# A change to a kernel

A Trainium2 kernel in raw Bass for eight cores. Each change is traced through the code before it is run; then its result is given, and at the end why.

## The inputs

From the reference program:

~~~python
kernel_name = 'mk_recurrent_d1_jaxref_2048_f9881f'
def setup_inputs(seed: int = 0):
    np.random.seed(seed)
    _w = jnp.asarray
    def _L0_attn_setup():
        import jax, jax.numpy as jnp
        import numpy as np
        H = 16
        KVH = 4
        D = 128
        HID = 2048
        EPS = 1e-06
        GROUPS = H // KVH
        def elu_plus_one(x):
            return jax.nn.elu(x) + 1.0
        def _repeat_kv(x, b, s):
            x = x.reshape(b, s, KVH, 1, D)
            x = jnp.broadcast_to(x, (b, s, KVH, GROUPS, D))
            return x.reshape(b, s, H * D)
        def _split_heads(x, b, s, nh):
            return x.reshape(b, s, nh, D).transpose(0, 2, 1, 3)
        key = jax.random.key(seed)
        ks = jax.random.split(key, 8)
        s = 0.02
        return {'hidden_states': jax.random.normal(ks[0], (2, 4096, HID), jnp.float32), 'Wq': jax.random.normal(ks[1], (H * D, HID), jnp.float32) * s, 'bq': jnp.zeros((H * D,), jnp.float32), 'Wk': jax.random.normal(ks[2], (KVH * D, HID), jnp.float32) * s, 'bk': jnp.zeros((KVH * D,), jnp.float32), 'Wv': jax.random.normal(ks[3], (KVH * D, HID), jnp.float32) * s, 'bv': jnp.zeros((KVH * D,), jnp.float32), 'Wo': jax.random.normal(ks[4], (HID, H * D), jnp.float32) * s}
    _L0_attn_in = _L0_attn_setup()
    def _L0_ffn_setup():
        import jax, jax.numpy as jnp
        import numpy as np
        @jax.custom_vjp
        def ste_sign(x):
            return jnp.sign(x)
        def _ste_fwd(x):
            return (jnp.sign(x), None)
        def _ste_bwd(_, g):
            return (g,)
        ste_sign.defvjp(_ste_fwd, _ste_bwd)
        D_MODEL = 2048
        D_HIDDEN = 8192
        key = jax.random.key(seed)
        k_x, k_up, k_dn = jax.random.split(key, 3)
        x = jax.random.normal(k_x, (2, 2048, D_MODEL), dtype=jnp.float32)
        up_weight = jax.random.normal(k_up, (D_HIDDEN, D_MODEL), dtype=jnp.float32) * 0.02
        down_weight = jax.random.normal(k_dn, (D_MODEL, D_HIDDEN), dtype=jnp.float32) * 0.02
        up_scale = jnp.ones((D_HIDDEN,), dtype=jnp.float32)
        down_scale = jnp.ones((D_MODEL,), dtype=jnp.float32)
        output_scale = jnp.ones((1,), dtype=jnp.float32)
        return {'x': x, 'up_weight': up_weight, 'down_weight': down_weight, 'up_scale': up_scale, 'down_scale': down_scale, 'output_scale': output_scale}
    _L0_ffn_in = _L0_ffn_setup()
    _d = {
        "L0_attn_hidden_states": _L0_attn_in["hidden_states"],
        "L0_attn_Wq": _L0_attn_in["Wq"],
        "L0_attn_bq": _L0_attn_in["bq"],
        "L0_attn_Wk": _L0_attn_in["Wk"],
        "L0_attn_bk": _L0_attn_in["bk"],
        "L0_attn_Wv": _L0_attn_in["Wv"],
        "L0_attn_bv": _L0_attn_in["bv"],
        "L0_attn_Wo": _L0_attn_in["Wo"],
        "L0_ffn_up_weight": _L0_ffn_in["up_weight"],
        "L0_ffn_down_weight": _L0_ffn_in["down_weight"],
        "L0_ffn_up_scale": _L0_ffn_in["up_scale"],
        "L0_ffn_down_scale": _L0_ffn_in["down_scale"],
        "L0_ffn_output_scale": _L0_ffn_in["output_scale"],
    }
    _x0 = _d["L0_attn_hidden_states"]
    _d["L0_attn_hidden_states"] = jax.random.normal(jax.random.fold_in(jax.random.key(seed), 1), (4, 4096, 2048), dtype=_x0.dtype)
    del _x0
    return _d
~~~

## The kernel

This version passes the check below.

~~~python
import numpy as np
from contextlib import ExitStack
import concourse.bass as bass
import concourse.mybir as mybir
from concourse.bass_utils import run_bass_kernel_spmd
F32 = mybir.dt.float32
BF16 = mybir.dt.bfloat16
AF = mybir.ActivationFunctionType
ALU = mybir.AluOpType
B, S, DM, H, KVH, DH = 4, 4096, 2048, 16, 4, 8192
KD = KVH * 128
DC = DM // 128
HC = DH // 128
G = H // KVH
T = S // 2
CT = 1024
NCH = T // CT
NSUB = S // 128
NOWN = T // 128
NG = DM // 512
TB = CT // 512
TT = CT // 128
NW = 6
NR = 4
UNITS = H + HC + HC
U0 = H
D0 = H + HC
NP = DM // 512
JQ = HC // 4
KB32 = 32768
def is_signed(u):
    return U0 <= u < UNITS
def is_query(u):
    return u % UNITS < U0
def query_loads(u):
    return sum(1 for v in range(u % NW, u + 1, NW) if is_query(v))
def sign_loads(u):
    return sum(1 for v in range(u % NW, u + 1, NW) if not is_query(v) and not is_signed(v))
def sign_stores(u):
    return sum(1 for v in range(u % NW, u + 1, NW) if is_signed(v))
def build():
    nc = bass.Bass("TRN2", target_bir_lowering=False)
    def ext(name, shape, kind="ExternalInput", dt=F32):
        return nc.dram_tensor(name, shape, dt, kind=kind)
    x_own = ext("x_own", [T, DM])
    x_oth = ext("x_oth", [T, DM])
    wq_pre = ext("wq_pre", [H, 128, DM])
    wo_pre = ext("wo_pre", [NP, 128, H * 512])
    up_pre = ext("up_pre", [HC, 128, DM])
    dn_pre = ext("dn_pre", [HC, 128, DM])
    wk_cm = ext("wk_cm", [128, DC * KD])
    wv_cm = ext("wv_cm", [128, DC * KD])
    bq_d = ext("bq_t", [128, H])
    bk_d = ext("bk_r", [1, KD])
    bv_d = ext("bv_r", [1, KD])
    us_d = ext("us_t", [128, HC])
    ds_d = ext("ds_r", [1, DM])
    os_d = ext("os_r", [1, 1])
    y_d = ext("y", [T, DM], "ExternalOutput")
    sgnS = ext("sgnS", [2 * HC, 128, DM], "Internal", BF16)
    xnS = ext("xnS", [128, DC * CT], "Internal", BF16)
    sS = ext("sS", [T // 128, NP, 128, 512], "Internal", BF16)
    with ExitStack() as top:
        def sem(name):
            return top.enter_context(nc.semaphore(name))
        def sb(name, shape, dt):
            return top.enter_context(nc.sbuf_tensor(name, shape, dt))
        ident = sb("ident", [128, 128], BF16)
        kvb = sb("kvb", [128, KD], BF16)
        ksbc = sb("ksbc", [128, KVH * 128], BF16)
        ksf = sb("ksf", [128, KVH], F32)
        ones_b = sb("ones_b", [128, 128], BF16)
        ceps5 = sb("ceps5", [128, 1], F32)
        ceps6 = sb("ceps6", [128, 1], F32)
        bq_t = sb("bq_tb", [128, H], F32)
        usc = sb("uscb", [128, HC], F32)
        os_bc = sb("os_bc", [128, 1], F32)
        bn24 = [sb(f"bn24_{i}", [128, 6 * NG], F32) for i in range(4)]
        mv = [sb(f"mv{i}", [128, 2], F32) for i in range(4)]
        lnv = [sb(f"lnv{i}", [128, 1], F32) for i in range(4)]
        rstd = [sb(f"rstd{i}", [128, 1], F32) for i in range(4)]
        negmr = [sb(f"negmr{i}", [128, 1], F32) for i in range(4)]
        wring = [sb(f"wring{i}", [128, DM], BF16) for i in range(NW)]
        raw_slab = sb("raw_slab", [128, NR * DM], BF16)
        big = sb("big", [128, 5 * KB32 // 2], BF16)
        def part(slab, byte0, nbytes, dt):
            piece = slab[:, byte0 // 2:(byte0 + nbytes) // 2]
            return piece if dt == BF16 else piece.bitcast(dt)
        def blk(k, byte0, nbytes, dt):
            return part(big, k * KB32 + byte0, nbytes, dt)
        raw = [part(raw_slab, i * 4096, 4096, BF16) for i in range(NR)]
        kb = [part(raw_slab, i * 2048, 2048, F32) for i in range(2)]
        ke = [part(raw_slab, 4096 + i * 2048, 2048, F32) for i in range(2)]
        sk_t = [part(raw_slab, 8192 + i * 1024, 1024, BF16) for i in range(2)]
        v_t = [part(raw_slab, 10240 + i * 1024, 1024, BF16) for i in range(2)]
        bk_bc = part(raw_slab, 12288, 2048, F32)
        bv_bc = part(raw_slab, 14336, 2048, F32)
        x_t = [blk(0, i * 8192, 8192, F32) for i in range(4)]
        xn_tm = [blk(1, i * 4096, 4096, BF16) for i in range(4)]
        xo = [blk(1, 16384 + i * 4096, 4096, BF16) for i in range(4)]
        wkb = blk(2, 0, 16384, BF16)
        wvb = blk(2, 16384, 16384, BF16)
        xn_first = blk(4, 0, KB32, BF16)
        xn_second_tmp = blk(3, 0, KB32, BF16)
        xn_second = blk(0, 0, KB32, BF16)
        xnT = [xn_first, xn_second]
        attn_t = blk(2, 0, KB32, BF16)
        wo_sl = [blk(3, i * 16384, 16384, BF16) for i in range(2)]
        e_q = [blk(1, i * 2048, 2048, F32) for i in range(4)]
        r_q = [blk(1, 8192 + i * 2048, 2048, F32) for i in range(4)]
        sq_t = [blk(1, 16384 + i * 1024, 1024, BF16) for i in range(4)]
        lnn = [blk(1, 20480 + i * 2048, 2048, F32) for i in range(2)]
        rec = [blk(1, 24576 + i * 2048, 2048, F32) for i in range(2)]
        s_st = [blk(1, 28672 + i * 1024, 1024, BF16) for i in range(4)]
        HBLK = [[0, 1, 2, 3], [4, 1, 2, 3]]
        def hid(c, j):
            return blk(HBLK[c][j // 16], (j % 16) * 2048, 2048, BF16)
        EBLK = [4, 0]
        dsb = [[blk(EBLK[c], i * 2048, 2048, F32) for i in range(2)] for c in range(2)]
        tb = [[blk(EBLK[c], 4096 + i * 2048, 2048, F32) for i in range(8)] for c in range(2)]
        s_ld = [[blk(EBLK[c], 20480 + i * 1024, 1024, BF16) for i in range(4)] for c in range(2)]
        x_ld = [[blk(EBLK[c], 24576 + i * 2048, 2048, F32) for i in range(4)] for c in range(2)]
        s_ld2 = [part(raw_slab, i * 1024, 1024, BF16) for i in range(4)]
        x_ld2 = [part(raw_slab, 4096 + i * 2048, 2048, F32) for i in range(4)]
        def gate_bufs(c, half):
            if c == 1 and half == 1:
                return s_ld2, x_ld2
            return s_ld[c], x_ld[c]
        with ExitStack() as pa:
            ps_tr = [pa.enter_context(nc.psum_tensor(f"ps_tr{i}", [128, DM], BF16))
                     for i in range(2)]
            ps_k = pa.enter_context(nc.psum_tensor("ps_k", [128, 512], F32))
            ps_v = pa.enter_context(nc.psum_tensor("ps_v", [128, 512], F32))
            ps_kv = pa.enter_context(nc.psum_tensor("ps_kv", [128, KD], F32))
            ps_ks = pa.enter_context(nc.psum_tensor("ps_ks", [128, KVH], F32))
        PS = [top.enter_context(nc.psum_tensor(f"psc{i}", [128, 512], F32)) for i in range(8)]
        RING = [PS[0:4], PS[4:8]]
        AUX = [PS[4:8], PS[0:4]]
        smalls_in = sem("smalls_in")
        ident_s = sem("ident_s")
        ones_s = sem("ones_s")
        wk_in = [sem(f"wk_in{i}") for i in range(4)]
        wv_in = [sem(f"wv_in{i}") for i in range(4)]
        x_in = [sem(f"x_in{i}") for i in range(4)]
        stats = sem("stats")
        aggr = sem("aggr")
        lnv_s = sem("lnv_s")
        rstd_s = sem("rstd_s")
        negmr_s = sem("negmr_s")
        xn_s = sem("xn_s")
        tr_s = sem("tr_s")
        fm_s = sem("fm_s")
        kps_s = sem("kps_s")
        vps_s = sem("vps_s")
        kb_s = sem("kb_s")
        kneg_s = sem("kneg_s")
        ke_s = sem("ke_s")
        sk_s = sem("sk_s")
        vt_s = sem("vt_s")
        kv_s = sem("kv_s")
        ksf_s = sem("ksf_s")
        kvb_s = sem("kvb_s")
        xn_out = sem("xn_out")
        xn_back = sem("xn_back")
        w_in = [sem(f"w_in{i}") for i in range(NW)]
        sg_in = [sem(f"sg_in{i}") for i in range(NW)]
        w_out = [sem(f"w_out{i}") for i in range(NW)]
        raw_in = [sem(f"raw_in{i}") for i in range(NR)]
        sgn_s = sem("sgn_s")
        unit_s = sem("unit_s")
        eq_s = sem("eq_s")
        rq_s = sem("rq_s")
        sq_s = sem("sq_s")
        nps_s = sem("nps_s")
        pm_s = sem("pm_s")
        lnn_s = sem("lnn_s")
        rec_s = sem("rec_s")
        attn_s = sem("attn_s")
        wo_in = [sem(f"wo_in{i}") for i in range(2)]
        wops_s = sem("wops_s")
        wev_s = sem("wev_s")
        s_out = [sem(f"s_out{i}") for i in range(4)]
        relu_s = sem("relu_s")
        dna_s = sem("dna_s")
        dsb_in = [sem(f"dsb_in{i}") for i in range(2)]
        s_in = [sem(f"s_in{i}") for i in range(4)]
        xr_in = [sem(f"xr_in{i}") for i in range(4)]
        tmul_s = sem("tmul_s")
        silu_s = sem("silu_s")
        gs_s = sem("gs_s")
        yadd_s = sem("yadd_s")
        y_out = [sem(f"y_out{i}") for i in range(8)]
        def xn_dst(st):
            if st < TT:
                return xn_first.rearrange("p (d t) -> p d t", d=DC)[:, :, st * 128:(st + 1) * 128]
            if st < NOWN:
                k = st - TT
                return xn_second_tmp.rearrange(
                    "p (d t) -> p d t", d=DC)[:, :, k * 128:(k + 1) * 128]
            return xo[st % 4].rearrange("p (d t) -> p d t", d=DC)
        def slot_free(e, u):
            if u >= NW:
                e.wait_ge(unit_s, u - NW + 1)
                if is_signed(u - NW):
                    e.wait_ge(w_out[u % NW], 16 * sign_stores(u - NW))
        def tensor_program(e):
            def transposes(st):
                e.wait_ge(xn_s, st + 1)
                if st == 0:
                    e.wait_ge(ident_s, 2)
                if st >= 2:
                    e.wait_ge(fm_s, st - 1)
                for dc in range(DC):
                    mm = e.transpose(ps_tr[st % 2][:, dc * 128:(dc + 1) * 128],
                                     xn_tm[st % 4][:, dc * 128:(dc + 1) * 128], ident[:])
                mm.then_inc(tr_s, 1)
            def kv_sum(st):
                p = st % 2
                e.wait_ge(sk_s, st + 1)
                e.wait_ge(vt_s, st + 1)
                if st == 0:
                    e.wait_ge(ones_s, 3)
                for kh in range(KVH):
                    first = st == 0 and kh == 0
                    final = st == NSUB - 1 and kh == KVH - 1
                    cols = slice(kh * 128, (kh + 1) * 128)
                    e.matmul(ps_kv[:, cols], sk_t[p][:, cols], v_t[p][:, cols],
                             start=first, stop=final, skip_group_check=True)
                    mm = e.matmul(ps_ks[:, kh:kh + 1], sk_t[p][:, cols], ones_b[:, 0:1],
                                  start=first, stop=final, skip_group_check=True)
                mm.then_inc(kv_s, 1)
            transposes(0)
            for st in range(NSUB):
                if st + 1 < NSUB:
                    transposes(st + 1)
                xd = xn_dst(st)
                e.wait_ge(fm_s, st + 1)
                if st >= 1:
                    e.wait_ge(kb_s, st)
                for dc in range(DC):
                    if st == 0 and dc % 4 == 0:
                        e.wait_ge(wk_in[dc // 4], 16)
                    mm = e.matmul(ps_k[:, :], xd[:, dc, :], wkb[:, dc * KD:(dc + 1) * KD],
                                  start=(dc == 0), stop=(dc == DC - 1))
                mm.then_inc(kps_s, 1)
                if st >= 1:
                    e.wait_ge(vt_s, st)
                for dc in range(DC):
                    if st == 0 and dc % 4 == 0:
                        e.wait_ge(wv_in[dc // 4], 16)
                    mm = e.matmul(ps_v[:, :], xd[:, dc, :], wvb[:, dc * KD:(dc + 1) * KD],
                                  start=(dc == 0), stop=(dc == DC - 1))
                mm.then_inc(vps_s, 1)
                if st >= 1:
                    kv_sum(st - 1)
            def weights_ready(c, u):
                g = c * UNITS + u
                if is_signed(g):
                    e.wait_ge(sgn_s, u - U0 + 1)
                elif is_query(g):
                    e.wait_ge(w_in[g % NW], 16 * query_loads(g))
                else:
                    e.wait_ge(sg_in[g % NW], 16 * sign_loads(g))
            def ring_unit(c, u):
                g = c * UNITS + u
                weights_ready(c, u)
                if u == 0 and c == 1:
                    e.wait_ge(xn_back, 16)
                if u < 2:
                    if c == 0:
                        e.wait_ge(fm_s, NSUB)
                    else:
                        e.wait_ge(tmul_s, 28)
                elif u - 2 < H:
                    e.wait_ge(rq_s, 2 * (c * H + u - 1))
                    e.wait_ge(eq_s, 2 * (c * H + u - 1))
                else:
                    e.wait_ge(relu_s, 2 * (c * HC + u - 1 - U0))
                for dc in range(DC):
                    for b in range(TB):
                        mm = e.matmul(RING[c][(u % 2) * 2 + b][:, :],
                                      wring[g % NW][:, dc * 128:(dc + 1) * 128],
                                      xnT[c][:, dc * CT + b * 512:dc * CT + (b + 1) * 512],
                                      start=(dc == 0), stop=(dc == DC - 1))
                mm.then_inc(unit_s, 1)
            def attn_tail(c, f):
                n = c * H + f
                kh = f // G
                cols = slice(kh * 128, (kh + 1) * 128)
                if f == 0 and c == 0:
                    e.wait_ge(kvb_s, 5)
                    e.wait_ge(kb_s, NSUB)
                    e.wait_ge(vt_s, NSUB)
                elif f == 0:
                    e.wait_ge(tmul_s, 32)
                for b in range(TB):
                    e.wait_ge(sq_s, 2 * n + b + 1)
                    if f >= 1:
                        e.wait_ge(lnn_s, 2 * (n - 1) + b + 1)
                    e.matmul(AUX[c][2 + b][:, :], ksbc[:, cols], sq_t[(f % 2) * 2 + b],
                             start=True, stop=True).then_inc(nps_s, 1)
                for b in range(TB):
                    if f >= 1:
                        e.wait_ge(attn_s, 2 * (n - 1) + b + 1)
                    e.matmul(AUX[c][b][:, :], kvb[:, cols], sq_t[(f % 2) * 2 + b],
                             start=True, stop=True).then_inc(pm_s, 1)
            def down_half(c, q, half):
                g = c * UNITS + D0 + q
                p, jq = q // JQ, q % JQ
                banks = AUX[c] if half == 0 else RING[c]
                if half == 0:
                    weights_ready(c, D0 + q)
                if p == 0:
                    e.wait_ge(relu_s, 2 * (c * HC + 4 * jq + 4))
                if jq == 0:
                    if p >= 1:
                        e.wait_ge(tmul_s, c * 32 + (p - 1) * 8 + half * 4 + 4)
                    elif half == 0:
                        e.wait_ge(wev_s, 32 * (c + 1))
                    else:
                        e.wait_ge(relu_s, 2 * HC * (c + 1))
                for jj in range(4):
                    j = jq * 4 + jj
                    h = hid(c, j)
                    for t in range(4):
                        col = (half * 4 + t) * 128
                        mm = e.matmul(banks[t][:, :], h[:, col:col + 128],
                                      wring[g % NW][:, jj * 512:(jj + 1) * 512],
                                      start=(j == 0), stop=(j == HC - 1))
                if half == 1:
                    mm.then_inc(unit_s, 1)
                elif jq == JQ - 1:
                    mm.then_inc(dna_s, 1)
            for c in range(NCH):
                for f in range(H):
                    ring_unit(c, f)
                    if c == 0 and f == 0:
                        kv_sum(NSUB - 1)
                    if f >= 1:
                        attn_tail(c, f - 1)
                ring_unit(c, U0)
                attn_tail(c, H - 1)
                ring_unit(c, U0 + 1)
                for nb in range(NP):
                    e.wait_ge(wo_in[nb % 2], 16 * (c * 2 + nb // 2 + 1))
                    for t in range(TT):
                        m = nb * TT + t
                        if m == 0:
                            e.wait_ge(attn_s, 2 * H * (c + 1))
                            e.wait_ge(lnn_s, 2 * H * (c + 1))
                        elif m >= 4:
                            e.wait_ge(wev_s, c * 32 + m - 3)
                        for h in range(H):
                            mm = e.matmul(AUX[c][m % 4][:, :],
                                          attn_t[:, h * CT + t * 128:h * CT + (t + 1) * 128],
                                          wo_sl[nb % 2][:, h * 512:(h + 1) * 512],
                                          start=(h == 0), stop=(h == H - 1))
                        mm.then_inc(wops_s, 1)
                for u in range(U0 + 2, D0):
                    ring_unit(c, u)
                for q in range(HC):
                    down_half(c, q, 0)
                    if q >= 1:
                        down_half(c, q - 1, 1)
                down_half(c, HC - 1, 1)
        def vector_program(e):
            def ln_stats(st):
                sl = st % 4
                e.wait_ge(x_in[sl], 16 * (st // 4 + 1))
                if st >= 4:
                    e.wait_ge(negmr_s, st - 3)
                    e.wait_ge(lnv_s, st - 3)
                for g in range(NG):
                    e.bn_stats(bn24[sl][:, g * 6:(g + 1) * 6],
                               x_t[sl][:, g * 512:(g + 1) * 512]).then_inc(stats, 1)
                e.wait_ge(stats, NG * (st + 1))
                e.bn_aggr(mv[sl][:], bn24[sl][:]).then_inc(aggr, 1)
            def ln_shift(st):
                sl = st % 4
                e.wait_ge(rstd_s, st + 1)
                if st >= 4:
                    e.wait_ge(xn_s, st - 3)
                e.scalar_tensor_tensor(negmr[sl][:], mv[sl][:, 0:1], -1.0, rstd[sl][:],
                                       ALU.mult, ALU.mult).then_inc(negmr_s, 1)
            def to_features(st):
                e.wait_ge(tr_s, st + 1)
                if st >= NOWN + 4:
                    e.wait_ge(vps_s, st - 3)
                e.tensor_copy(xn_dst(st), ps_tr[st % 2][:, :].rearrange(
                    "p (d t) -> p d t", d=DC)).then_inc(fm_s, 1)
            e.memset(ones_b[:], 1.0).then_inc(ones_s, 1)
            e.memset(ceps5[:], 1e-5).then_inc(ones_s, 1)
            e.memset(ceps6[:], 1e-6).then_inc(ones_s, 1)
            for st in range(3):
                ln_stats(st)
                ln_shift(st)
            to_features(0)
            for st in range(NSUB):
                p = st % 2
                if st + 1 < NSUB:
                    to_features(st + 1)
                if st + 3 < NSUB:
                    ln_stats(st + 3)
                e.wait_ge(kps_s, st + 1)
                if st == 0:
                    e.wait_ge(smalls_in, 16 * 5)
                if st >= 2:
                    e.wait_ge(sk_s, st - 1)
                e.tensor_tensor(kb[p], ps_k[:, :], bk_bc, ALU.add).then_inc(kb_s, 1)
                e.wait_ge(kb_s, st + 1)
                e.tensor_scalar_min(ke[p], kb[p], 0.0).then_inc(kneg_s, 1)
                if st + 3 < NSUB:
                    ln_shift(st + 3)
                e.wait_ge(ke_s, st + 1)
                if st >= 2:
                    e.wait_ge(kv_s, st - 1)
                e.scalar_tensor_tensor(sk_t[p], kb[p], 0.0, ke[p],
                                       ALU.max, ALU.add).then_inc(sk_s, 1)
                e.wait_ge(vps_s, st + 1)
                e.tensor_tensor(v_t[p], ps_v[:, :], bv_bc, ALU.add).then_inc(vt_s, 1)
            def q_act(c, f):
                n = c * H + f
                e.wait_ge(unit_s, c * UNITS + f + 1)
                for b in range(TB):
                    i = (f % 2) * 2 + b
                    if f >= 2:
                        e.wait_ge(sq_s, 2 * (n - 2) + b + 1)
                    if b == 1:
                        e.wait_ge(eq_s, 2 * n + 1)
                    e.tensor_scalar(r_q[i], RING[c][i][:, :], bq_t[:, f:f + 1], 0.0,
                                    ALU.add, ALU.max).then_inc(rq_s, 1)
                for b in range(TB):
                    i = (f % 2) * 2 + b
                    e.wait_ge(eq_s, 2 * n + 2 - b)
                    e.wait_ge(rq_s, 2 * n + b + 1)
                    if f >= 2:
                        e.wait_ge(pm_s, 2 * (n - 2) + b + 1)
                    e.scalar_tensor_tensor(sq_t[i], e_q[i], 1.0, r_q[i],
                                           ALU.min, ALU.add).then_inc(sq_s, 1)
            def attn_scale(c, f):
                n = c * H + f
                for b in range(TB):
                    e.wait_ge(rec_s, 2 * n + b + 1)
                    e.wait_ge(pm_s, 2 * n + b + 1)
                    e.tensor_tensor(attn_t[:, f * CT + b * 512:f * CT + (b + 1) * 512],
                                    AUX[c][b][:, :], rec[b], ALU.mult).then_inc(attn_s, 1)
            def relu(c, u):
                j = u - U0
                e.wait_ge(unit_s, c * UNITS + u + 1)
                if c == 1 and j == 0:
                    for k in range(8):
                        e.wait_ge(y_out[k], 16 * NP)
                if j == 16:
                    for k in range(4):
                        e.wait_ge(s_out[k], 16 * 8 * (c + 1))
                for b in range(TB):
                    e.tensor_scalar(hid(c, j)[:, b * 512:(b + 1) * 512],
                                    RING[c][(u % 2) * 2 + b][:, :], usc[:, j:j + 1], 0.0,
                                    ALU.mult, ALU.max).then_inc(relu_s, 1)
            def gate(c, p, half):
                grp = (c * NP + p) * 2 + half
                banks = AUX[c] if half == 0 else RING[c]
                if half == 0:
                    e.wait_ge(dna_s, c * NP + p + 1)
                    e.wait_ge(dsb_in[p % 2], 16 * (c * 2 + p // 2 + 1))
                else:
                    e.wait_ge(unit_s, c * UNITS + D0 + (p + 1) * JQ)
                for t in range(4):
                    k = half * 4 + t
                    if c * NP + p >= 1:
                        e.wait_ge(y_out[k], 16 * (c * NP + p))
                    e.tensor_tensor(tb[c][k], banks[t][:, :], dsb[c][p % 2],
                                    ALU.mult).then_inc(tmul_s, 1)
                for t in range(4):
                    k = half * 4 + t
                    e.wait_ge(silu_s, grp * 4 + t + 1)
                    e.wait_ge(s_in[t], 16 * (grp + 1))
                    e.tensor_tensor(tb[c][k], tb[c][k], gate_bufs(c, half)[0][t],
                                    ALU.mult).then_inc(gs_s, 1)
                for t in range(4):
                    k = half * 4 + t
                    e.wait_ge(gs_s, grp * 4 + t + 1)
                    e.wait_ge(xr_in[t], 16 * (grp + 1))
                    e.tensor_tensor(tb[c][k], tb[c][k], gate_bufs(c, half)[1][t],
                                    ALU.add).then_inc(yadd_s, 1)
            for c in range(NCH):
                for f in range(H):
                    q_act(c, f)
                    if c == 0 and f == 0:
                        e.wait_ge(kv_s, NSUB)
                        e.tensor_copy(kvb[:], ps_kv[:, :]).then_inc(kvb_s, 1)
                        e.tensor_copy(ksf[:], ps_ks[:, :]).then_inc(ksf_s, 1)
                        e.wait_ge(ksf_s, 1)
                        for kh in range(KVH):
                            e.tensor_scalar(ksbc[:, kh * 128:(kh + 1) * 128], ones_b[:],
                                            ksf[:, kh:kh + 1], None,
                                            ALU.mult).then_inc(kvb_s, 1)
                    if f >= 1:
                        attn_scale(c, f - 1)
                relu(c, U0)
                attn_scale(c, H - 1)
                for u in range(U0 + 1, D0):
                    relu(c, u)
                for p in range(NP):
                    gate(c, p, 0)
                    gate(c, p, 1)
        def scalar_program(e):
            def ln_rstd(st):
                sl = st % 4
                e.wait_ge(aggr, st + 1)
                if st >= 4:
                    e.wait_ge(negmr_s, st - 3)
                e.activation(lnv[sl][:], mv[sl][:, 1:2], AF.Ln, bias=ceps5[:]).then_inc(lnv_s, 1)
                e.wait_ge(lnv_s, st + 1)
                e.activation(rstd[sl][:], lnv[sl][:], AF.Exp, scale=-0.5).then_inc(rstd_s, 1)
            def ln_apply(st):
                sl = st % 4
                e.wait_ge(negmr_s, st + 1)
                if st >= 4:
                    e.wait_ge(tr_s, st - 3)
                e.activation(xn_tm[sl], x_t[sl], AF.Identity,
                             scale=rstd[sl][:], bias=negmr[sl][:]).then_inc(xn_s, 1)
            e.dma_start(bq_t[:], bq_d[:, :]).then_inc(smalls_in, 16)
            e.dma_start(usc[:], us_d[:, :]).then_inc(smalls_in, 16)
            e.dma_start(os_bc[:], os_d[0:1, :].broadcast_to([128, 1])).then_inc(smalls_in, 16)
            e.dma_start(bk_bc, bk_d[0:1, :].broadcast_to([128, KD])).then_inc(smalls_in, 16)
            e.dma_start(bv_bc, bv_d[0:1, :].broadcast_to([128, KD])).then_inc(smalls_in, 16)
            e.wait_ge(ones_s, 3)
            for st in range(3):
                ln_rstd(st)
                ln_apply(st)
            for st in range(NSUB):
                if st + 3 < NSUB:
                    ln_rstd(st + 3)
                e.wait_ge(kneg_s, st + 1)
                e.activation(ke[st % 2], ke[st % 2], AF.Exp).then_inc(ke_s, 1)
                if st + 3 < NSUB:
                    ln_apply(st + 3)
            def q_exp(c, f):
                n = c * H + f
                e.wait_ge(unit_s, c * UNITS + f + 1)
                if c == 0 and f == 0:
                    e.wait_ge(smalls_in, 16 * 5)
                for b in (1, 0):
                    i = (f % 2) * 2 + b
                    if f >= 2:
                        e.wait_ge(sq_s, 2 * (n - 2) + b + 1)
                    if b == 0:
                        e.wait_ge(rq_s, 2 * n + 1)
                    e.activation(e_q[i], RING[c][i][:, :], AF.Exp,
                                 bias=bq_t[:, f:f + 1]).then_inc(eq_s, 1)
            def recip(c, f):
                n = c * H + f
                for b in range(TB):
                    e.wait_ge(nps_s, 2 * n + b + 1)
                    if n >= 1:
                        e.wait_ge(rec_s, 2 * (n - 1) + b + 1)
                    e.activation(lnn[b], AUX[c][2 + b][:, :], AF.Ln,
                                 bias=ceps6[:]).then_inc(lnn_s, 1)
                for b in range(TB):
                    e.wait_ge(lnn_s, 2 * n + b + 1)
                    if n >= 1:
                        e.wait_ge(attn_s, 2 * (n - 1) + b + 1)
                    e.activation(rec[b], lnn[b], AF.Exp, scale=-1.0).then_inc(rec_s, 1)
            def sign(u):
                r = u - U0
                e.wait_ge(raw_in[r % NR], 16 * (r // NR + 1))
                slot_free(e, u)
                e.sign(wring[u % NW][:], raw[r % NR]).then_inc(sgn_s, 1)
            def silu(c, p, half):
                grp = (c * NP + p) * 2 + half
                for t in range(4):
                    k = half * 4 + t
                    e.wait_ge(tmul_s, grp * 4 + t + 1)
                    e.activation(tb[c][k], tb[c][k], AF.Silu, scale=os_bc[:]).then_inc(silu_s, 1)
            for c in range(NCH):
                for f in range(H):
                    q_exp(c, f)
                    if f >= 1:
                        recip(c, f - 1)
                    if c == 0 and f + NW >= U0:
                        sign(f + NW)
                recip(c, H - 1)
                if c == 0:
                    sign(U0 + NW)
                    sign(U0 + 1 + NW)
                for m in range(NP * TT):
                    i = c * 32 + m
                    e.wait_ge(wops_s, i + 1)
                    if i >= 4:
                        e.wait_ge(s_out[m % 4], 16 * (i // 4))
                    e.copy(s_st[m % 4], AUX[c][m % 4][:, :]).then_inc(wev_s, 1)
                if c == 0:
                    for u in range(U0 + 2 + NW, D0 + NW):
                        sign(u)
                for q in range(HC):
                    if q % JQ == JQ - 2:
                        silu(c, q // JQ, 0)
                    if c == 0 and q + NW < HC:
                        sign(D0 + q + NW)
                    if q % JQ == JQ - 1:
                        silu(c, q // JQ, 1)
        def gpsimd_program(e):
            def w_load(c, f):
                g = c * UNITS + f
                slot_free(e, g)
                e.dma_start(wring[g % NW][:], wq_pre[f, :, :]).then_inc(w_in[g % NW], 16)
            def wo_load(c, nb):
                if nb >= 2:
                    e.wait_ge(wops_s, c * 32 + (nb - 1) * TT)
                elif c == 0:
                    e.wait_ge(xn_out, 16)
                    e.wait_ge(vps_s, NOWN)
                else:
                    e.wait_ge(unit_s, UNITS)
                e.dma_start(wo_sl[nb % 2], wo_pre[nb, :, :]).then_inc(wo_in[nb % 2], 16)
            def raw_load(r):
                if r >= NR:
                    e.wait_ge(sgn_s, r - NR + 1)
                else:
                    e.wait_ge(kv_s, NSUB)
                src = up_pre[r, :, :] if r < HC else dn_pre[r - HC, :, :]
                e.dma_start(raw[r % NR], src).then_inc(raw_in[r % NR], 16)
            for i in range(4):
                cols = slice(i * 4 * KD, (i + 1) * 4 * KD)
                e.dma_start(wkb[:, cols], wk_cm[:, cols]).then_inc(wk_in[i], 16)
            e.memset(ident[:], 0.0).then_inc(ident_s, 1)
            e.wait_ge(ident_s, 1)
            e.affine_select(out=ident[:], in_=ident[:], compare_op=ALU.not_equal,
                            fill=1.0, base=0, pattern=[[-1, 128]],
                            channel_multiplier=1).then_inc(ident_s, 1)
            for i in range(4):
                cols = slice(i * 4 * KD, (i + 1) * 4 * KD)
                e.dma_start(wvb[:, cols], wv_cm[:, cols]).then_inc(wv_in[i], 16)
            e.wait_ge(fm_s, 8)
            for f in range(NW):
                w_load(0, f)
            wo_load(0, 0)
            wo_load(0, 1)
            for r in range(NR):
                raw_load(r)
            for f in range(NW, H):
                w_load(0, f)
            for r in range(NR, NR + 8):
                raw_load(r)
            wo_load(0, 2)
            wo_load(0, 3)
            for r in range(NR + 8, 2 * HC):
                raw_load(r)
            for f in range(NW + 2):
                w_load(1, f)
            wo_load(1, 0)
            for f in range(NW + 2, NW + 6):
                w_load(1, f)
            wo_load(1, 1)
            for f in range(NW + 6, H):
                w_load(1, f)
            wo_load(1, 2)
            wo_load(1, 3)
        def sync_program(e):
            def x_load(st):
                sl = st % 4
                src = x_own if st < NOWN else x_oth
                r0 = (st % NOWN) * 128
                if st >= 4:
                    e.wait_ge(xn_s, st - 3)
                    e.wait_ge(aggr, st - 3)
                e.dma_start(x_t[sl], src[r0:r0 + 128, :]).then_inc(x_in[sl], 16)
            def sign_store(u):
                e.wait_ge(sgn_s, u - U0 + 1)
                e.dma_start(sgnS[u - U0, :, :], wring[u % NW][:]).then_inc(w_out[u % NW], 16)
            def sign_load(u):
                g = UNITS + u
                slot_free(e, g)
                e.wait_ge(w_out[u % NW], 16 * sign_stores(u))
                e.dma_start(wring[g % NW][:], sgnS[u - U0, :, :]).then_inc(sg_in[g % NW], 16)
            def unit_step(c, u):
                if c == 0:
                    sign_store(u)
                else:
                    sign_load(u)
            def s_store(c, m):
                nb, t = m // TT, m % TT
                e.wait_ge(wev_s, c * 32 + m + 1)
                e.dma_start(sS[c * TT + t, nb, :, :], s_st[m % 4]).then_inc(s_out[m % 4], 16)
            def rows(c, half, t):
                r0 = c * CT + (half * 4 + t) * 128
                return slice(r0, r0 + 128)
            def gate_loads(c, p, half):
                grp = (c * NP + p) * 2 + half
                cols = slice(p * 512, (p + 1) * 512)
                if p == 0 and half == 0:
                    e.wait_ge(unit_s, c * UNITS + D0)
                    for k in range(4):
                        e.wait_ge(s_out[k], 16 * 8 * (c + 1))
                if half == 0:
                    if c * NP + p >= 2:
                        e.wait_ge(tmul_s, (c * NP + p - 1) * 8)
                    e.dma_start(dsb[c][p % 2],
                                ds_d[0:1, cols].broadcast_to([128, 512])).then_inc(
                                    dsb_in[p % 2], 16)
                sl, xl = gate_bufs(c, half)
                before = grp if c == 0 or grp == 8 else grp - 1
                if before >= 1:
                    e.wait_ge(yadd_s, before * 4)
                for t in range(4):
                    e.dma_start(sl[t], sS[c * TT + half * 4 + t, p, :, :]).then_inc(
                        s_in[t], 16)
                    e.dma_start(xl[t], x_own[rows(c, half, t), cols]).then_inc(
                        xr_in[t], 16)
            def y_stores(c, p, half):
                grp = (c * NP + p) * 2 + half
                cols = slice(p * 512, (p + 1) * 512)
                for t in range(4):
                    k = half * 4 + t
                    e.wait_ge(yadd_s, grp * 4 + t + 1)
                    e.dma_start(y_d[rows(c, half, t), cols], tb[c][k]).then_inc(y_out[k], 16)
            x_load(0)
            e.wait_ge(wk_in[1], 16)
            x_load(1)
            e.wait_ge(wk_in[3], 16)
            x_load(2)
            e.wait_ge(wv_in[1], 16)
            x_load(3)
            e.wait_ge(wv_in[3], 16)
            for st in range(NSUB):
                if st == NOWN:
                    e.wait_ge(fm_s, NOWN)
                    e.dma_start(xnS[:, :], xn_second_tmp).then_inc(xn_out, 16)
                if st + 4 < NSUB:
                    x_load(st + 4)
            for c in range(NCH):
                for u in range(U0, U0 + 8):
                    unit_step(c, u)
                for m in range(NP * TT):
                    s_store(c, m)
                for u in range(U0 + 8, D0):
                    unit_step(c, u)
                for q in range(HC):
                    p, jq = q // JQ, q % JQ
                    unit_step(c, D0 + q)
                    if jq == 6 and p >= 1:
                        y_stores(c, p - 1, 0)
                        if c == 0:
                            gate_loads(c, p - 1, 1)
                    if jq == 9 and p >= 1:
                        y_stores(c, p - 1, 1)
                    if jq == 12:
                        gate_loads(c, p, 0)
                        if c == 1:
                            gate_loads(c, p, 1)
                    if c == 0 and q == HC - 4:
                        e.wait_ge(unit_s, D0 + 3 * JQ + 4)
                        e.dma_start(xn_second, xnS[:, :]).then_inc(xn_back, 16)
                y_stores(c, NP - 1, 0)
                if c == 0:
                    gate_loads(c, NP - 1, 1)
                y_stores(c, NP - 1, 1)
            for k in range(8):
                e.wait_ge(y_out[k], 16 * NP * NCH)
        with nc.Block() as block:
            block.tensor(tensor_program)
            block.vector(vector_program)
            block.scalar(scalar_program)
            block.gpsimd(gpsimd_program)
            block.sync(sync_program)
    return nc
def _host_layout(inputs):
    x = np.asarray(inputs["L0_attn_hidden_states"])
    Wq = np.asarray(inputs["L0_attn_Wq"])
    Wo = np.asarray(inputs["L0_attn_Wo"])
    up = np.asarray(inputs["L0_ffn_up_weight"])
    dn = np.asarray(inputs["L0_ffn_down_weight"])
    shared = dict(
        wq_pre=np.ascontiguousarray(
            Wq.reshape(H, 128, DC, 128).transpose(0, 3, 2, 1).reshape(H, 128, DM)),
        wo_pre=np.ascontiguousarray(
            Wo.reshape(NP, 512, H, 128).transpose(0, 3, 2, 1).reshape(NP, 128, H * 512)),
        up_pre=np.ascontiguousarray(
            up.reshape(HC, 128, DC, 128).transpose(0, 3, 2, 1).reshape(HC, 128, DM)),
        dn_pre=np.ascontiguousarray(
            dn.T.reshape(JQ, 4, 128, NP, 512).transpose(3, 0, 2, 1, 4).reshape(HC, 128, DM)),
        wk_cm=np.ascontiguousarray(
            np.asarray(inputs["L0_attn_Wk"]).T.reshape(DC, 128, KD)
            .transpose(1, 0, 2).reshape(128, DC * KD)),
        wv_cm=np.ascontiguousarray(
            np.asarray(inputs["L0_attn_Wv"]).T.reshape(DC, 128, KD)
            .transpose(1, 0, 2).reshape(128, DC * KD)),
        bq_t=np.ascontiguousarray(np.asarray(inputs["L0_attn_bq"]).reshape(H, 128).T),
        bk_r=np.ascontiguousarray(np.asarray(inputs["L0_attn_bk"]).reshape(1, KD)),
        bv_r=np.ascontiguousarray(np.asarray(inputs["L0_attn_bv"]).reshape(1, KD)),
        us_t=np.ascontiguousarray(
            np.asarray(inputs["L0_ffn_up_scale"]).reshape(HC, 128).T),
        ds_r=np.ascontiguousarray(
            np.asarray(inputs["L0_ffn_down_scale"]).reshape(1, DM)),
        os_r=np.ascontiguousarray(
            np.asarray(inputs["L0_ffn_output_scale"]).reshape(1, 1)),
    )
    in_maps = []
    for c in range(2 * B):
        b, h = c // 2, c % 2
        m = dict(shared)
        m["x_own"] = np.ascontiguousarray(x[b, h * T:(h + 1) * T])
        m["x_oth"] = np.ascontiguousarray(x[b, (1 - h) * T:(2 - h) * T])
        in_maps.append(m)
    return in_maps
def kernel(**inputs):
    in_maps = _host_layout(inputs)
    nc = build()
    res = run_bass_kernel_spmd(nc, in_maps, core_ids=list(range(2 * B)))
    y = np.empty((B, S, DM), dtype=np.float32)
    for c in range(2 * B):
        b, h = c // 2, c % 2
        y[b, h * T:(h + 1) * T] = res.results[c]["y"]
    return y
~~~

## The check

Each version is built for the chip and then run in the instruction-level simulator with its race detector on. The run must end, and the outputs must be finite and agree with the reference within bounds. A version can fail by a data race, a semaphore race, a deadlock, NaN or inf, wrong values, a read of memory that it has not written, or a refusal by the build. The simulator fills memory that was never written with NaN and refuses most reads of bytes that still belong to an earlier tile.

## Change 1, to the kernel above

~~~diff
--- before.py
+++ after.py
@@ -122,8 +122,10 @@
         x_ld = [[blk(EBLK[c], 24576 + i * 2048, 2048, F32) for i in range(4)] for c in range(2)]
         s_ld2 = [part(raw_slab, i * 1024, 1024, BF16) for i in range(4)]
         x_ld2 = [part(raw_slab, 4096 + i * 2048, 2048, F32) for i in range(4)]
-        def gate_bufs(c, half):
-            if c == 1 and half == 1:
+        def own_bufs(c, p, half):
+            return half == 1 and (c == 1 or p == NP - 1)
+        def gate_bufs(c, p, half):
+            if own_bufs(c, p, half):
                 return s_ld2, x_ld2
             return s_ld[c], x_ld[c]
         with ExitStack() as pa:
@@ -145,6 +147,7 @@
         stats = sem("stats")
         aggr = sem("aggr")
         lnv_s = sem("lnv_s")
+        warm_s = sem("warm_s")
         rstd_s = sem("rstd_s")
         negmr_s = sem("negmr_s")
         xn_s = sem("xn_s")
@@ -231,7 +234,7 @@
                 mm.then_inc(kv_s, 1)
             transposes(0)
             for st in range(NSUB):
-                if st + 1 < NSUB:
+                if 1 <= st < NSUB - 1:
                     transposes(st + 1)
                 xd = xn_dst(st)
                 e.wait_ge(fm_s, st + 1)
@@ -243,6 +246,8 @@
                     mm = e.matmul(ps_k[:, :], xd[:, dc, :], wkb[:, dc * KD:(dc + 1) * KD],
                                   start=(dc == 0), stop=(dc == DC - 1))
                 mm.then_inc(kps_s, 1)
+                if st == 0:
+                    transposes(1)
                 if st >= 1:
                     e.wait_ge(vt_s, st)
                 for dc in range(DC):
@@ -391,10 +396,12 @@
             e.memset(ones_b[:], 1.0).then_inc(ones_s, 1)
             e.memset(ceps5[:], 1e-5).then_inc(ones_s, 1)
             e.memset(ceps6[:], 1e-6).then_inc(ones_s, 1)
-            for st in range(3):
+            ln_stats(0)
+            ln_shift(0)
+            to_features(0)
+            for st in range(1, 3):
                 ln_stats(st)
                 ln_shift(st)
-            to_features(0)
             for st in range(NSUB):
                 p = st % 2
                 if st + 1 < NSUB:
@@ -475,13 +482,13 @@
                     k = half * 4 + t
                     e.wait_ge(silu_s, grp * 4 + t + 1)
                     e.wait_ge(s_in[t], 16 * (grp + 1))
-                    e.tensor_tensor(tb[c][k], tb[c][k], gate_bufs(c, half)[0][t],
+                    e.tensor_tensor(tb[c][k], tb[c][k], gate_bufs(c, p, half)[0][t],
                                     ALU.mult).then_inc(gs_s, 1)
                 for t in range(4):
                     k = half * 4 + t
                     e.wait_ge(gs_s, grp * 4 + t + 1)
                     e.wait_ge(xr_in[t], 16 * (grp + 1))
-                    e.tensor_tensor(tb[c][k], tb[c][k], gate_bufs(c, half)[1][t],
+                    e.tensor_tensor(tb[c][k], tb[c][k], gate_bufs(c, p, half)[1][t],
                                     ALU.add).then_inc(yadd_s, 1)
             for c in range(NCH):
                 for f in range(H):
@@ -526,6 +533,7 @@
             e.dma_start(bk_bc, bk_d[0:1, :].broadcast_to([128, KD])).then_inc(smalls_in, 16)
             e.dma_start(bv_bc, bv_d[0:1, :].broadcast_to([128, KD])).then_inc(smalls_in, 16)
             e.wait_ge(ones_s, 3)
+            e.activation(rec[0][:, 0:1], ceps5[:], AF.Ln).then_inc(warm_s, 1)
             for st in range(3):
                 ln_rstd(st)
                 ln_apply(st)
@@ -647,13 +655,13 @@
             wo_load(0, 3)
             for r in range(NR + 8, 2 * HC):
                 raw_load(r)
-            for f in range(NW + 2):
+            for f in range(NW + 4):
                 w_load(1, f)
             wo_load(1, 0)
-            for f in range(NW + 2, NW + 6):
+            for f in range(NW + 4, NW + 7):
                 w_load(1, f)
             wo_load(1, 1)
-            for f in range(NW + 6, H):
+            for f in range(NW + 7, H):
                 w_load(1, f)
             wo_load(1, 2)
             wo_load(1, 3)
@@ -699,10 +707,12 @@
                     e.dma_start(dsb[c][p % 2],
                                 ds_d[0:1, cols].broadcast_to([128, 512])).then_inc(
                                     dsb_in[p % 2], 16)
-                sl, xl = gate_bufs(c, half)
-                before = grp if c == 0 or grp == 8 else grp - 1
+                sl, xl = gate_bufs(c, p, half)
+                before = grp - 1 if own_bufs(c, p, half) or (c == 1 and p >= 1) else grp
                 if before >= 1:
                     e.wait_ge(yadd_s, before * 4)
+                if own_bufs(c, p, half):
+                    e.wait_ge(sgn_s, 2 * HC)
                 for t in range(4):
                     e.dma_start(sl[t], sS[c * TT + half * 4 + t, p, :, :]).then_inc(
                         s_in[t], 16)
@@ -741,20 +751,18 @@
                     unit_step(c, D0 + q)
                     if jq == 6 and p >= 1:
                         y_stores(c, p - 1, 0)
-                        if c == 0:
+                        if not own_bufs(c, p - 1, 1):
                             gate_loads(c, p - 1, 1)
                     if jq == 9 and p >= 1:
                         y_stores(c, p - 1, 1)
                     if jq == 12:
                         gate_loads(c, p, 0)
-                        if c == 1:
+                        if own_bufs(c, p, 1):
                             gate_loads(c, p, 1)
                     if c == 0 and q == HC - 4:
                         e.wait_ge(unit_s, D0 + 3 * JQ + 4)
                         e.dma_start(xn_second, xnS[:, :]).then_inc(xn_back, 16)
                 y_stores(c, NP - 1, 0)
-                if c == 0:
-                    gate_loads(c, NP - 1, 1)
                 y_stores(c, NP - 1, 1)
             for k in range(8):
                 e.wait_ge(y_out[k], 16 * NP * NCH)
~~~

### Trace

1. The hunks in order.
- `own_bufs` sends chunk 0's group (p=3, half 1) to `s_ld2`/`x_ld2` in `raw_slab`.
- A new semaphore `warm_s`.
- TensorE: `transposes(1)` moves behind the `ps_k` matmuls of st=0 (`ps_tr[1]`, `tr_s`, `xn_s`).
- VectorE: `to_features(0)` moves ahead of `ln_stats(1)`; `gate` calls `gate_bufs(c, p, half)`.
- ScalarE: a new Ln from `ceps5` into `rec[0][:, 0:1]`, incrementing `warm_s`.
- GpSimd: `wo_load(1, 0)` now follows `w_load(1, 9)` and `wo_load(1, 1)` follows `w_load(1, 12)`.
- Sync: a new `before`, a wait on `sgn_s`, and `gate_loads(0, 3, 1)` moved to q=60.

2. Does the new prologue order close a cycle?
- `to_features(0)` waits `tr_s >= 1`. `transposes(0)` waits `xn_s >= 1` and `ident_s >= 2`. `ln_apply(0)` waits `negmr_s >= 1`, given by `ln_shift(0)`, which is earlier on VectorE.
- At st=0 TensorE waits `fm_s >= 1`, runs the K matmuls, then `transposes(1)` waits `xn_s >= 2`. That needs `ln_shift(1)`, which sits before VectorE's loop and depends on `to_features(0)` ahead of it, on `x_in[1]` and on ScalarE.
- VectorE's `to_features(1)` waits `tr_s >= 2`, then the loop waits `kps_s >= 1`, already given.
- At st=1, `transposes(2)` waits `fm_s >= 1` before overwriting `ps_tr[0]`. The last call is `transposes(31)` at st=30.
- `tr_s` still counts 0, 1, 2 … 31 in order, 32 increments. No cycle forms.

3. The warm-up activation: operands and bytes.
- `ceps5` is written by a memset and `e.wait_ge(ones_s, 3)` stands directly before the read. The output is an fp32 [128, 1] SBUF slice, legal for ScalarE. Ln(1e-5) is finite.
- `rec[0]` is `blk(1, 24576, 2048)`, so the write covers bytes 24576–24579 of block 1.
- `xo[i]` is `blk(1, 16384 + i * 4096, …)`, so `xo[2]` begins at 24576. The bytes are shared.

4. Is that write ordered before the next writer of those bytes?
- The first write to `xo[2]` is `to_features(18)` on VectorE (18 % 4 = 2). Nothing waits on `warm_s`.
- The warm-up is followed by `ln_rstd(0)`: wait `aggr >= 1`, Ln with `.then_inc(lnv_s, 1)`, `e.wait_ge(lnv_s, 1)`, Exp with `.then_inc(rstd_s, 1)`.
- The Trainium skill, page "PSUM — Partial Sum Buffer", states that ScalarE's queue is strict FIFO and that an increment attached to an engine instruction fires on its completion. It warns that an increment on a trailing nop does not; these increments sit on activations.
- `to_features(18)` waits `tr_s >= 19`, from `transposes(18)`, which waits `xn_s >= 19`. That is the completion of `ln_apply(18)`, dozens of ScalarE activations behind the warm-up in the same FIFO, with self-waits between them.
- The chain from a later ScalarE completion through TensorE to VectorE orders the two writes. Nothing reads the warm-up value: `xo[2]` is fully rewritten, and `recip` writes `rec[b]` whole before `attn_scale` reads it.

5. GpSimd order against TensorE in chunk 1 (`UNITS` = 144).
- `w_load(1, f)` has g = 144+f and waits `unit_s >= 139+f`. For f=9 that is 148, so `ring_unit(1, 3)` must finish; for f=12 it is 151, `ring_unit(1, 6)`; for f=15 it is 154.
- Those units need weights f ≤ 9 at most, each loaded earlier in GpSimd's order.
- `wo_in` is first waited on after `ring_unit(1, U0 + 1)`, so no query unit waits for the data of a `wo_load`.
- `wo_load(1, 0)` keeps `e.wait_ge(unit_s, UNITS)` before overwriting block 3, which held `hid(0, 48..63)`. The counts on `wo_in` and `w_in` are unchanged.

6. The value of `before`, with grp = (4c+p)·2+half.
- grp 0–6: `before` = grp, as earlier.
- grp 7 is own: `before` = 6, wait `yadd_s >= 24` (earlier 28).
- grp 8: not own and p = 0, so 8, wait 32, as earlier.
- grp 9, 11, 13, 15: own, grp−1. grp 10, 12, 14: grp−1. All equal the earlier values.
- Only grp 7 changes.

7. Who last touched the bytes grp 7 now loads?
- `s_ld2` covers bytes 0–4095 of `raw_slab` (`raw[0]`) and `x_ld2` covers 4096–12287 (`raw[1]`, `raw[2]`).
- The last signs read r = 124, 125, 126, 127 from slots 0–3. `e.wait_ge(sgn_s, 2 * HC)` waits for 128, which is all signs: U0..D0+5 gives 70, and q = 0..57 gives 58.
- Each sign waited `raw_in`, so the raw DMAs have landed too.
- `gate(0, 3, 1)` reads the same buffers after `s_in[t] >= 128` and `xr_in[t] >= 128`.
- The next writer is grp 9, which waits `yadd_s >= 32`, the completion of grp 7's four adds. The multiplies precede those through `gs_s`.
- The source `sS` is covered by the `s_out` waits at p=0, half 0.

8. Can Sync block at q=60?
- `sign(143)` runs at ScalarE q=57. `slot_free` needs `unit_s >= 138` and the store of unit 137, issued at Sync q=57, before q=60.
- `unit_s >= 138` needs `down_half(0, 57, 1)`. On the way TensorE waits `tmul_s >= 20` and `>= 24` at q=48, from `gate(0, 2, 0)` and `gate(0, 2, 1)`.
- `gate(0, 2, 1)` reaches its tmul after group 4's adds (loads at q=44) and `y_out >= 32` (stores at q=41).
- `yadd_s >= 24` needs group 5's loads, issued at q=54, and `silu(0, 2, 1)` at ScalarE q=47.
- Every prerequisite is issued before q=60 on Sync.

9. Two loads in flight on one semaphore?
- At q=60, groups 6 and 7 are now issued back to back, and both increment `s_in[t]` and `xr_in[t]` by 16.
- Before them each semaphore holds 96. `gate(0, 3, 0)` waits `s_in[t] >= 16 * 7 = 112`.
- The Trainium skill, page "DMA: Bandwidth & Descriptors", says that with two DMAs in flight on one semaphore the later one's engine completions can fill the count before the earlier has landed.
- So 112 could be met by a mix, unless a line ties the value to group 6 alone.

10. Testing that suspicion for the waits between the two groups.
- `gate_loads(0, 3, 0)` waits `tmul_s >= 16` and `yadd_s >= 24`, then issues eight DMAs.
- `gate_loads(0, 3, 1)` waits `yadd_s >= 24` again and `sgn_s >= 128`. Neither involves group 6's completion.
- VectorE's wait for 112 is preceded by `dna_s >= 4`, `dsb_in[1] >= 32`, `y_out` and `silu_s >= 25`. `dsb_in` was issued before both groups. `dna_s >= 4` does not need the Sync step at q ≥ 60.
- No line ties the value 112 to group 6 alone.

11. Is this pattern new in kind?
- In the unchanged code, chunk 1 issues groups 8 and 9 together at jq=12 with `before` = 8 for both, and waits 144 on the same semaphores. Groups 10/11 wait 36 and 40, which also does not cover group 10's landing.
- That version passed with the detector on. This is evidence about the check, not a closing line: by the printed lines the wait at 112 stays formally ambiguous.
- The facts that reduce the exposure: both DMAs per semaphore come from one queue with one shape, and the consumer arrives only after `down_half(0, 63, 0)` and the silu. `before` and the waits of grp 7 match those of grp 9 in structure.

12. The removed trailing `gate_loads(c, NP - 1, 1)` carried `yadd_s >= 28`.
- That guarded the reuse of `s_ld[0]`, which grp 7 no longer uses.
- `y_stores(0, 3, 0)` still waits `yadd_s` up to 28.
- Load totals per semaphore stay at 16 groups, in grp order.

13. Weighing. No deadlock, unwritten read or illegal operand was found.
- The riskiest new data access is grp 7's DMA into `raw_slab`, closed by `e.wait_ge(sgn_s, 2 * HC)`; its reuse is closed by `yadd_s >= 32`.
- The shared-semaphore wait of step 10 is the open risk, and of a form the check has accepted in chunk 1.
- The unwaited warm-up write ranks below it.
- The forecast is a pass.

Verdict before the run: it passes the check (chance of passing: 77 in 100).

### Result

The version failed with a semaphore race.

~~~text
SemaphoreRace: DVE (I-14743) waits for semaphore $180 s_in0 >= 112, which can be met by SP (I-18168) (incremented it to 112) and also by SP (I-18178) (incremented it to 128): on hardware the wait may pass after either.
~~~

## Trying a fix

Steps 9 and 10 found it: `s_in0 >= 112` is DVE's group 6 wait; SP I-18168 is group 6's load, I-18178 group 7's. Group 7's issue must follow group 6's completion. The `own_bufs` branch supplies that for `xr_in` and chunk 1's pairs too.

~~~diff
--- before.py
+++ after.py
@@ -714,4 +714,7 @@
                 if own_bufs(c, p, half):
                     e.wait_ge(sgn_s, 2 * HC)
+                    for t in range(4):
+                        e.wait_ge(s_in[t], 16 * grp)
+                        e.wait_ge(xr_in[t], 16 * grp)
                 for t in range(4):
                     e.dma_start(sl[t], sS[c * TT + half * 4 + t, p, :, :]).then_inc(
~~~

Before group 7 is issued, SP now sees 112 on every `s_in[t]` and `xr_in[t]`, so the increments to 128 come after those that DVE's wait counts. Groups 9, 11, 13 and 15 get the same order. Totals stay unchanged. The new risk is SP blocking, but each awaited load was issued just before and needs nothing later from SP. A second hidden fault, such as the unwaited warm-up write, remains possible but unlikely. Chance of passing: 90 in 100.

The patched version passed the check.

The run confirms that Sync's waits on `s_in[t]` and `xr_in[t]` remove the semaphore race; the patched version was not run on a chip. The fault is cured with more order than needed: groups 6 and 7 no longer load together, and the chunk 1 pairs, which passed without these waits, give up that overlap too. The try's "must" is too strong: with semaphores of its own, group 7 could load beside group 6. The early issue at q=60 stays. No run tested the `xr_in` or chunk 1 waits alone.

## Why change 1 failed

The rule is in the Trainium skill, page "DMA: Bandwidth & Descriptors": each DMA engine posts its own +1, so a later DMA can fill an earlier one's count. A chip could read stale `s_ld` partitions (not run). Before the change the trailing `gate_loads(0, 3, 1)` waited `yadd_s >= 28`, reached only after group 6 was consumed; the moved call waits 24.

The trace in hindsight. Steps 9 and 10 reached the fault: "No line ties the value 112 to group 6 alone." Step 11 then discounted it, and step 13 called it "of a form the check has accepted in chunk 1". The trace never ran step 10's test on chunk 1. There `unit_step` calls `sign_load`, and `weights_ready` waits `sg_in`; in chunk 0 these are `sign_store` and `sgn_s`. Only chunk 1 therefore has later Sync loads (jq=13–15), issued after both groups, completing ahead of `dna_s`. By the DMA page each engine's increment lands after its earlier writes, and these loads span 128 partitions; likely this is why the check accepted chunk 1.

Step 11's fault is to count that pair, and the matching waits of grp 9, as lowering the risk. One queue and one shape do not close the race either, since engines finish independently. Nor does the consumer's late arrival: `down_half(0, 63, 0)` and the silu do not wait for group 6's loads. Step 12 missed that `yadd_s >= 28` also separated the two increments. The unwaited warm-up write remains in the patched version, which passed.

To carry over. When a DMA is moved earlier so that two loads on one semaphore are in flight and a wait counts only the earlier one, find the line that orders the later load's increment after the wait or after the increments that the wait counts, or that orders the earlier load's landing before the wait. A similar pair elsewhere in passing code counts only once its protecting chain has been found and shown to exist at the new place.
